# A change to a kernel

A Trainium2 kernel in Tile for eight cores. Each change is traced through the code before it is run; then its result is given, and at the end why.

## The inputs

From the reference program:

~~~python
kernel_name = 'mk_recurrent_d1_jaxref_r8_281d79'
~~~

The reference program's inputs, by name, type and shape, before any split over the cores:

~~~text
L0_attn_x: bfloat16 [16, 256, 128]
L0_attn_Wq: bfloat16 [128, 128]
L0_attn_Aq: bfloat16 [128, 8]
L0_attn_Bq: bfloat16 [8, 128]
L0_attn_Wk: bfloat16 [128, 128]
L0_attn_Ak: bfloat16 [128, 8]
L0_attn_Bk: bfloat16 [8, 128]
L0_attn_Wv: bfloat16 [128, 128]
L0_attn_Av: bfloat16 [128, 8]
L0_attn_Bv: bfloat16 [8, 128]
L0_attn_Wp: bfloat16 [128, 128]
L0_ffn_W1: bfloat16 [8, 128, 512]
L0_ffn_b1: bfloat16 [8, 512]
L0_ffn_W2: bfloat16 [8, 512, 128]
L0_ffn_b2: bfloat16 [8, 128]
L0_ffn_Wr: bfloat16 [128, 8]
L0_ffn_br: bfloat16 [8]
~~~

## The kernel

This version passes the check below.

~~~python
import contextlib
import numpy as np
import ml_dtypes
import concourse.bass as bass
import concourse.tile as tile
from concourse import mybir
from concourse.libnrt import PhysicalAddress, get_dma_mask_from_physical, logical_to_physical_core_id
BF = mybir.dt.bfloat16
F16 = mybir.dt.float16
F32 = mybir.dt.float32
ACTF = mybir.ActivationFunctionType
OP = mybir.AluOpType
AX = mybir.AxisListType
NEG = -1.0e30
MROW = 11
MSC = 64.0
CAP = 128
def input_shard_spec():
    return {"L0_attn_x": (("core_a", "core_b", "hbm"), None, None)}
def _bc(ap, axis, n):
    shape = list(ap.shape)
    shape[axis] = n
    return ap.broadcast_to(shape)
def _consts():
    ident = np.eye(128)
    k = np.arange(32)[:, None]
    c = np.arange(32)[None, :]
    u = np.arange(224)[None, :]
    tri1 = np.where((c > k) | (k == 31), NEG, 0.0)
    win1 = np.where(k == 31, u < 96, (u - 96 == k)).astype(np.float64)
    tri2 = np.where((k > c) | (k == 0), NEG, 0.0)
    win2 = np.where(k == 0, u >= 128, (u - 96 == k)).astype(np.float64)
    mc = np.tile(np.concatenate([tri1, tri2, win1, win2], axis=1), (4, 1))
    jt = np.zeros((128, 256))
    for p in range(128):
        if p % 32 in (8, 9, 10):
            jt[p] = np.arange(256)
        if p % 32 == MROW:
            jt[p] = MSC
    start = 2.0 ** (-(2.0 ** (-(4 - 3))))
    slopes = [np.float32(start * start**i) for i in range(16)]
    al = np.zeros((128, 4), np.float32)
    for g in range(4):
        for r in range(4):
            s = np.float32(slopes[4 * g + r])
            for k in range(3):
                part = np.float32(s.astype(ml_dtypes.bfloat16))
                al[32 * r + 8 + k, g] = -part
                s = np.float32(s - part)
    rank = np.tile(8.0 - np.arange(8), (128, 1))
    base = np.tile(float(CAP) * np.arange(8), (128, 1))
    before = np.arange(128)[:, None] < np.arange(128)[None, :]
    p = np.arange(128)[:, None]
    never = 1e6 * (p % 8 >= 4)
    lo = CAP * (p // 8 * 4 + p % 4) + never
    slot = np.concatenate([p + CAP * np.arange(8), lo, lo + CAP, 0 * p + CAP * np.arange(9)], axis=1)
    return (
        np.concatenate([ident, al, rank, base], axis=1).astype(ml_dtypes.bfloat16),
        np.concatenate([jt, mc, before], axis=1).astype(ml_dtypes.bfloat16),
        np.arange(8 * CAP)[None, :].astype(np.float16),
        slot.astype(np.float32),
    )
def kernel(tc, ins, outs):
    nc = tc.nc
    x_d = ins["L0_attn_x"]
    out = outs[0]
    ca_np, cb_np, ci_np, cs_np = _consts()
    ca_d = nc.inline_tensor(ca_np, name="ca")
    cb_d = nc.inline_tensor(cb_np, name="cb")
    ci_d = nc.inline_tensor(ci_np, name="ci")
    cs_d = nc.inline_tensor(cs_np, name="cs")
    with (
        tc.sbuf_pool(name="s", bufs=1) as s,
        tc.sbuf_pool(name="w", bufs=2) as w,
        tc.psum_pool(name="pa", bufs=2) as pa,
        tc.psum_pool(name="pf", bufs=1) as pf,
        tc.psum_pool(name="pg", bufs=1) as pg,
        tc.psum_pool(name="py", bufs=1) as py,
        tc.psum_pool(name="pm", bufs=1) as pm,
    ):
        x = s.tile([128, 2, 2, 128], BF, name="x")
        ca = s.tile([128, 148], BF, name="ca")
        cb = s.tile([128, 896], BF, name="cb")
        ci = s.tile([128, 8 * CAP], F16, name="ci")
        cs = s.tile([128, 19], F32, name="cs")
        la = s.tile([128, 2, 32], BF, name="la")
        lav = s.tile([128, 32], BF, name="lav")
        lb = s.tile([64, 128], BF, name="lb")
        lbv = s.tile([8, 128], BF, name="lbv")
        wqkv = s.tile([128, 3, 128], BF, name="wqkv")
        wp = s.tile([128, 128], BF, name="wp")
        wr = s.tile([128, 8], BF, name="wr")
        br = s.tile([128, 8], BF, name="br")
        b1 = s.tile([8, 512], BF, name="b1")
        bT = s.tile([128, 8, 4], BF, name="bT")
        nbT = s.tile([128, 8, 4], BF, name="nbT")
        cst = s.tile([128, 128], BF, name="cst")
        nots = s.tile([128, 512], F16, name="nots")
        w1 = s.tile([128, 8, 512], BF, name="w1")
        w2 = s.tile([128, 8, 4, 128], BF, name="w2")
        nc.vector.memset(la[:], 0.0)
        nc.vector.memset(lav[:], 0.0)
        with tc.manual_schedule(engines={mybir.EngineType.SP, mybir.EngineType.Activation}):
            A = [ins["L0_attn_A" + n] for n in "qkv"]
            B = [ins["L0_attn_B" + n] for n in "qkv"]
            W = [ins["L0_attn_W" + n] for n in "qkv"]
            nc.sync.dma_start(out=x[:], in_=x_d[:, :, :].rearrange("b (p c) d -> p b c d", c=2))
            nc.scalar.dma_start(out=ca[:], in_=ca_d[:, :])
            nc.gpsimd.dma_start(out=la[:, 0, 0:8], in_=A[0][:, :])
            nc.sync.dma_start(out=wqkv[:, 0], in_=W[0][:, :])
            nc.scalar.dma_start(out=la[:, 1, 0:8], in_=A[1][:, :])
            nc.sync.dma_start(out=wqkv[:, 1], in_=W[1][:, :])
            nc.scalar.dma_start(out=lav[:, 0:8], in_=A[2][:, :])
            nc.scalar.preload_act_table_set("natural_log_exp_and_others")
            for i in range(3):
                nc.gpsimd.dma_start(out=lb[32 * i : 32 * i + 8, :] if i < 2 else lbv[:], in_=B[i][:, :])
            nc.sync.dma_start(out=wqkv[:, 2], in_=W[2][:, :])
            nc.sync.dma_start(out=wr[:], in_=ins["L0_ffn_Wr"][:, :])
            nc.sync.dma_start(out=cb[:], in_=cb_d[:, :])
            nc.sync.dma_start(out=br[:], in_=_bc(ins["L0_ffn_br"][:].unsqueeze(0), 0, 128))
            nc.sync.dma_start(out=ci[:], in_=_bc(ci_d[:, :], 0, 128))
            nc.sync.dma_start(out=cs[:], in_=cs_d[:, :])
            nc.sync.dma_start(out=wp[:], in_=ins["L0_attn_Wp"][:, :])
            for h in range(2):
                es = slice(4 * h, 4 * h + 4)
                nc.sync.dma_start(out=w1[:, es], in_=ins["L0_ffn_W1"][es].rearrange("e d h -> d e h"))
                nc.sync.dma_start(out=w2[:, es], in_=ins["L0_ffn_W2"][es].rearrange("e (p c) d -> p e c d", c=4))
        ident = ca[:, 0:128]
        alb = ca[:, 128:132]
        rank = ca[:, 132:140]
        base = ca[:, 140:148]
        before = cb[:, 768:896]
        jt = cb[:, 0:256]
        tri = cb[:, 256:320].rearrange("p (m c) -> p m c", m=2)
        win = cb[:, 320:768].rearrange("p (m u) -> p m u", m=2)
        wz = s.tile([128, 512], BF, name="wz")
        ones = s.tile([128, 128], BF, name="ones")
        every = [s.tile([128, 7, 256], BF, name=f"every{b}") for b in range(2)]
        nc.vector.memset(wz[:], 0.0)
        eps = s.tile([128, 1], F32, name="eps")
        nc.vector.memset(eps[:], 1e-5)
        psel = s.tile([128, 16, 32], BF, name="psel")
        nc.vector.memset(psel[:], 0.0)
        nc.vector.memset(ones[:], 1.0)
        nc.vector.memset(every[0][:], 0.0)
        nc.vector.memset(every[1][:, 3:7], 0.0)
        nc.gpsimd.tensor_copy(psel[:, :, 0:8], ident.rearrange("p (h d) -> p h d", d=8))
        psel = psel[:].rearrange("p h d -> p (h d)")
        nm = [s.tile([128, 128], BF, name=f"nm{i}") for i in range(2)]
        v1 = s.tile([128, 4, 16, 9], F16, name="v1")
        pz = py.tile([128, 512], F32, name="pz", tag="y")
        def pre(n):
            for _ in range(n):
                nc.tensor.matmul(pz[:], wz[:, 0:128], wz[:], start=True, stop=True)
        pre(6)
        al = s.tile([128, 4], F32, name="al")
        st = s.tile([128, 4, 6], F32, name="st")
        mv = s.tile([128, 4, 2], F32, name="mv")
        ve = s.tile([128, 4], F32, name="ve")
        rstd = s.tile([128, 4], F32, name="rstd")
        xn = s.tile([128, 4, 128], F16, name="xn")
        xc = x[:].rearrange("p b c d -> p (b c) d")
        aT = s.tile([64, 128], BF, name="aT")
        aTv = s.tile([32, 128], BF, name="aTv")
        xT = s.tile([128, 4, 128], BF, name="xT")
        we = s.tile([128, 3, 128], F16, name="we")
        wqT = s.tile([128, 512], F16, name="wqT")
        wkT = s.tile([128, 512], F16, name="wkT")
        wvT = s.tile([128, 128], F16, name="wvT")
        xnT = s.tile([128, 2, 256], F16, name="xnT")
        xnT2 = xnT[:].rearrange("d b t -> d (b t)")
        wpT = s.tile([128, 128], BF, name="wpT")
        mcs = s.tile([128, 4, 8], F32, name="mcs")
        lgc = s.tile([128, 4, 8], F32, name="lgc")
        rls = s.tile([128, 5, 8], F32, name="rls")
        pavs = s.tile([128, 128], F32, name="pavs")
        lmx = s.tile([128, 4], F32, name="lmx")
        eqm = s.tile([128, 4, 8], F32, name="eqm")
        idx = s.tile([128, 4], BF, name="idx")
        oh = s.tile([128, 4, 8], BF, name="oh")
        pc = s.tile([128, 4, 8], F32, name="pc")
        sid = s.tile([128, 4], F32, name="sid")
        sidh = s.tile([128, 4], F16, name="sidh")
        sidb = s.tile([128, 512], F16, name="sidb")
        flag = s.tile([128, 1], mybir.dt.int32, name="flag")
        qT = [s.tile([128, 2, 256], F16, name=f"qT{g}") for g in range(4)]
        kT = [s.tile([128, 2, 256], F16, name=f"kT{g}") for g in range(4)]
        with tc.manual_schedule(
            engines={mybir.EngineType.PE, mybir.EngineType.DVE, mybir.EngineType.Activation, mybir.EngineType.Pool}
        ):
            for c in range(4):
                nc.vector.bn_stats(st[:, c], xc[:, c])
            for c in range(4):
                nc.vector.bn_aggr(mv[:, c], st[:, c])
            nc.scalar.activation(ve[:], mv[:, :, 1], ACTF.Ln, bias=eps[:])
            nc.scalar.activation(rstd[:], ve[:], ACTF.Exp, scale=-0.5)
            nc.vector.tensor_copy(al[:], alb)
            paT = pf.tile([64, 128], BF, name="paT", tag="f")
            nc.tensor.transpose(paT[:], la[:].rearrange("p n r -> p (n r)"), ident)
            nc.vector.tensor_scalar(aT[:], paT[:], 2.0, None, OP.mult)
            pt = pg.tile([128, 4, 128], BF, name="pt", tag="g")
            for c in range(4):
                nc.tensor.transpose(pt[:, c], xc[:, c], ident)
            nc.scalar.copy(xT[:], pt[:])
            pab = pa.tile([128, 2, 512], F32, name="pab", tag="a")
            pav = pm.tile([128, 192], F32, name="pav", tag="m")
            for i in range(2):
                nc.tensor.matmul(pab[:, i, 0:128], aT[32 * i : 32 * i + 8, :], lb[32 * i : 32 * i + 8, :], start=True, stop=True)
            paTv = pav[0:32, 128:192].bitcast(BF)
            nc.tensor.transpose(paTv, lav[:], ident)
            pre(1)
            nc.vector.tensor_tensor(we[:, 0:2], pab[:, :, 0:128], wqkv[:, 0:2], OP.add)
            pwq = pf.tile([128, 512], F32, name="pwq", tag="f")
            nc.tensor.matmul(pwq[:], we[:, 0], psel, start=True, stop=True)
            pwk = pg.tile([128, 512], F32, name="pwk", tag="g")
            nc.tensor.matmul(pwk[:], we[:, 1], psel, start=True, stop=True)
            prl = pa.tile([128, 2, 512], F32, name="prl", tag="a")
            rl = prl[:, 0, 0:40].rearrange("p (n e) -> p n e", e=8)
            for c in range(4):
                nc.tensor.matmul(rl[:, c], xT[:, c], wr[:], start=True, stop=True)
            nc.tensor.matmul(rl[:, 4], ones[:], wr[:], start=True, stop=True)
            for c in range(4):
                nc.vector.tensor_scalar(xn[:, c], xc[:, c], mv[:, c, 0:1], rstd[:, c : c + 1], OP.subtract, OP.mult)
            ptn0 = py.tile([128, 2, 128], F32, name="ptn0", tag="y")
            for c in range(2):
                nc.tensor.matmul(ptn0[:, c], xn[:, c], ident, start=True, stop=True)
            nc.scalar.activation(wqT[:], pwq[:], ACTF.Copy, scale=1.0 / np.sqrt(8.0))
            nc.vector.tensor_copy(wkT[:], pwk[:])
            for _ in range(2):
                nc.tensor.matmul(prl[:, 1], wz[:, 0:128], wz[:], start=True, stop=True)
            nc.scalar.copy(rls[:], rl)
            nc.scalar.copy(xnT[:, 0].rearrange("d (p c) -> d p c", c=2), ptn0[:].rearrange("d c p -> d p c"))
            nc.scalar.activation(aTv[:], paTv, ACTF.Copy, scale=2.0)
            nc.gpsimd.memset(v1[:], 1.0)
            nc.gpsimd.memset(every[1][:, 0:3], 0.0)
            for i in range(2):
                nc.gpsimd.memset(nm[i][:], 0.0)
            nc.gpsimd.memset(cst[:], 0.0)
            nc.gpsimd.memset(nots[:], 1.0)
            def qproj(g, bank, b0=0, b1=2):
                pq = bank[0].tile([128, 512], F32, name="pq", tag=bank[1])
                n = 256 * (b1 - b0)
                xs = xnT[:, b0:b1].rearrange("d b t -> d (b t)")
                nc.tensor.matmul(pq[:, 0:n], wqT[:, g * 128 : g * 128 + 128], xs, start=True, stop=True)
                nc.scalar.activation(
                    qT[g][:, b0:b1].rearrange("p b t -> p (b t)"), pq[:, 0:n], ACTF.Identity, bias=al[:, g : g + 1]
                )
            def kproj(g, bank, eng=None, b0=0, b1=2):
                pk = bank[0].tile([128, 512], F32, name="pk", tag=bank[1])
                n = 256 * (b1 - b0)
                xs = xnT[:, b0:b1].rearrange("d b t -> d (b t)")
                pkv = pk[:, 0:n].rearrange("p (b t) -> p b t", t=256)
                nc.tensor.matmul(pk[:, 0:n], wkT[:, g * 128 : g * 128 + 128], xs, start=True, stop=eng is not None)
                if eng is not None:
                    eng.tensor_tensor(kT[g][:, b0:b1], pkv, _bc(jt.unsqueeze(1), 1, b1 - b0), OP.add)
                else:
                    nc.tensor.matmul(pk[:, 0:n], ident, _bc(jt.unsqueeze(1), 1, b1 - b0), start=False, stop=True)
                    nc.scalar.copy(kT[g][:, b0:b1], pkv)
            qproj(0, (pf, "f"), 0, 1)
            kproj(0, (pg, "g"), nc.vector, 0, 1)
            ptn1 = py.tile([128, 2, 128], F32, name="ptn1", tag="y")
            for c in range(2):
                nc.tensor.matmul(ptn1[:, c], xn[:, 2 + c], ident, start=True, stop=True)
            nc.tensor.matmul(pav[:, 0:128], aTv[0:8, :], lbv[:], start=True, stop=True)
            nc.scalar.copy(pavs[:], pav[:, 0:128])
            nc.scalar.copy(xnT[:, 1].rearrange("d (p c) -> d p c", c=2), ptn1[:].rearrange("d c p -> d p c"))
            rankb = _bc(rank.unsqueeze(1), 1, 4)
            nc.gpsimd.tensor_tensor(mcs[:], _bc(mv[:, :, 0:1], 2, 8), _bc(rls[:, 4:5], 1, 4), OP.mult)
            nc.gpsimd.tensor_tensor(lgc[:], rls[:, 0:4], mcs[:], OP.subtract)
            nc.gpsimd.tensor_tensor(lgc[:], lgc[:], _bc(rstd[:].unsqueeze(2), 2, 8), OP.mult)
            nc.gpsimd.tensor_tensor(lgc[:], lgc[:], _bc(br[:].unsqueeze(1), 1, 4), OP.add)
            def top():
                nc.vector.tensor_reduce(lmx[:], lgc[:], axis=AX.X, op=OP.max)
            def ranks():
                nc.vector.tensor_tensor(eqm[:], lgc[:], _bc(lmx[:].unsqueeze(2), 2, 8), OP.is_equal)
                nc.vector.tensor_tensor(eqm[:], eqm[:], rankb, OP.mult)
            def first():
                nc.vector.tensor_reduce(idx[:], eqm[:], axis=AX.X, op=OP.max)
            def onehot():
                nc.vector.tensor_tensor(oh[:], rankb, _bc(idx[:].unsqueeze(2), 2, 8), OP.is_equal)
            nc.gpsimd.tensor_tensor(we[:, 2], pavs[:], wqkv[:, 2], OP.add)
        nc.sync.dma_start(out=bT[:], in_=ins["L0_ffn_b1"][:, :].rearrange("e (p c) -> p e c", c=4))
        nc.sync.dma_start(out=b1[:], in_=ins["L0_ffn_b1"][:, :])
        nc.gpsimd.tensor_scalar(nbT[:], bT[:], -1.0, None, OP.mult)
        nc.sync.dma_start(out=cst[32:40], in_=ins["L0_ffn_b2"][:, :])
        sel = s.tile([128, 4, 8 * CAP], F16, name="sel")
        selT = s.tile([128, 8, 512], F16, name="selT")
        xg = s.tile([128, 8 * CAP], F16, name="xg")
        Y = s.tile([128, 8, 128], BF, name="Y")
        yacc = {}
        b1v = b1[:].rearrange("e (p c) -> e p c", c=4)
        def positions():
            pp = pf.tile([128, 5, 8], F32, name="pp", tag="f")
            nc.tensor.matmul(pp[:, 0:4], before, oh[:], start=True, stop=False, skip_group_check=True)
            for k in range(1, 5):
                nc.tensor.matmul(pp[:, k:5], ones[:], oh[:, 0 : 5 - k], start=False, stop=k == 4, skip_group_check=True)
            return pp
        def slots(pp):
            nc.vector.scalar_tensor_tensor(
                pc[:], pp[:, 0:4], CAP - 2.0, _bc(base.unsqueeze(1), 1, 4), OP.min, OP.add
            )
            nc.vector.tensor_reduce(flag[:], pp[:, 4], axis=AX.X, op=OP.max)
            nc.vector.tensor_tensor(pc[:], pc[:], oh[:], OP.mult)
        def slot_ids():
            nc.vector.tensor_reduce(sid[:], pc[:], axis=AX.X, op=OP.add)
            nc.vector.tensor_copy(sidh[:], sid[:])
        def bcast_slots():
            ps = pf.tile([128, 2, 2, 128], F32, name="psid", tag="f")
            for c in range(4):
                nc.tensor.matmul(
                    ps[:, c // 2, c % 2], _bc(sidh[:, c : c + 1], 1, 128), ident, start=True, stop=True
                )
            nc.scalar.copy(sidb[:].rearrange("d (b p c) -> d b c p", b=2, c=2), ps[:])
        def vproj():
            ps = pg.tile([128, 4, 128], F32, name="pv", tag="g")
            for c in range(4):
                nc.tensor.matmul(ps[:, c], xnT2[:, c * 128 : c * 128 + 128], wvT[:], start=True, stop=True)
            nc.scalar.copy(v1[:, :, :, 0:8], ps[:].rearrange("p c (h d) -> p c h d", d=8))
        def select(c, h):
            cols = slice(512 * h, 512 * h + 512)
            nc.vector.tensor_scalar(sel[:, c, cols], ci[:, cols], sid[:, c : c + 1], None, OP.is_equal)
        def selectT(eng, e):
            eng.tensor_scalar(selT[:, e], sidb[:], cs[:, e : e + 1], None, OP.is_equal)
        def absent():
            lt = w.tile([16, 512], F16, name="lt", bufs=1)
            nc.gpsimd.tensor_scalar(lt[:], sidb[0:16], cs[0:16, 8:9], None, OP.is_lt)
            nc.gpsimd.tensor_scalar(nots[0:16], sidb[0:16], cs[0:16, 9:10], None, OP.is_ge)
            nc.gpsimd.tensor_tensor(nots[0:16], nots[0:16], lt[:], OP.add)
        def gather(h, cs_):
            if 0 in cs_:
                yacc["x"] = (pf, py)[h].tile([128, 512], F32, name="pxg", tag="fy"[h])
            ps = yacc["x"]
            cols = slice(512 * h, 512 * h + 512)
            for c in cs_:
                nc.tensor.matmul(ps[:], xn[:, c], sel[:, c, cols], start=c == 0, stop=c == 3)
            if 3 not in cs_:
                return
            nc.scalar.copy(xg[:, cols], ps[:])
        hs = {}
        def up(e):
            ps = pf.tile([128, 4, 128], F32, name="ph", tag="f")
            w1v = w1[:, e].rearrange("d (p c) -> d p c", c=4)
            for c in range(4):
                nc.tensor.matmul(ps[:, c], w1v[:, :, c], xg[:, CAP * e : CAP * e + CAP], start=True, stop=True)
            h = w.tile([128, 4, 128], BF, name="h", bufs=3)
            nc.scalar.copy(h[:, :, CAP - 1], bT[:, e])
            n = CAP - 1
            nc.vector.tensor_tensor(h[:, :, 0:n], ps[:, :, 0:n], _bc(nbT[:, e].unsqueeze(2), 2, n), OP.max)
            hs[e] = h
        def down(e):
            q, i = divmod(e, 4)
            if i == 0:
                yacc["g"] = pg.tile([128, 4, 128], F32, name="pY", tag="g")
            ps = yacc["g"]
            for c in range(4):
                nc.tensor.matmul(ps[:, i], hs[e][:, c], w2[:, e, c], start=c == 0, stop=c == 3)
            if i % 2 == 1:
                nc.scalar.copy(Y[:, e - 1 : e + 1], ps[:, i - 1 : i + 1])
            if i == 3:
                (nc.gpsimd if q else nc.sync).dma_start(
                    out=cst[8 * q : 8 * q + 8], in_=Y[CAP - 2 : CAP, 4 * q : 4 * q + 4],
                )
        def unsort(e):
            if e == 0:
                yacc["y"] = py.tile([128, 512], F32, name="yT", tag="y")
            nc.tensor.matmul(yacc["y"][:], Y[:, e], selT[:, e], start=e == 0, stop=False)
        def consts():
            nc.tensor.matmul(yacc["y"][:], cst[:], nots[:], start=False, stop=True)
        def dense():
            yT = yacc["y"]
            nc.tensor.matmul(yT[:], wz[:, 0:128], wz[:], start=True, stop=False, skip_group_check=True)
            with tc.For_i(0, 8) as e:
                ge = w.tile([128, 512], F16, name="ge", bufs=1)
                xm = w.tile([128, 512], F16, name="xm", bufs=1)
                lo, hi = cs[:, bass.ds(e + 10, 1)], cs[:, bass.ds(e + 11, 1)]
                nc.vector.tensor_scalar(ge[:], sidb[:], lo, None, OP.is_ge)
                nc.vector.scalar_tensor_tensor(ge[:], sidb[:], hi, ge[:], OP.is_lt, OP.mult)
                nc.vector.tensor_tensor(xm[:], ge[:], xnT2, OP.mult)
                w1v = w1[:, bass.ds(e, 1)].rearrange("d o (p c) -> d (o p) c", c=4)
                for c in range(4):
                    ps = pf.tile([128, 512], F32, name="phd", tag="f")
                    nc.tensor.matmul(ps[:], w1v[:, :, c], xm[:], start=True, stop=False)
                    nc.tensor.matmul(ps[:], b1v[:, :, c], _bc(ident[0:8, bass.ds(e, 1)], 1, 512), start=False, stop=True)
                    h = w.tile([128, 512], BF, name="hd", bufs=2)
                    nc.scalar.activation(h[:], ps[:], ACTF.Relu)
                    w2v = w2[:, bass.ds(e, 1), c].rearrange("d o p -> d (o p)")
                    nc.tensor.matmul(yT[:], w2v, h[:], start=False, stop=False, skip_group_check=True)
            nc.vector.memset(cst[0:16], 0.0)
            warm(12, pf)
        mx = [s.tile([128, 4, 4, 3], F32, name=f"mx{b}") for b in range(2)]
        def rows(n):
            b, m = divmod(n, 8)
            return b, m // 2, (m % 2) ^ (m // 4)
        def masks(S, k, r, m):
            rg = slice(32 * r, 32 * r + 32)
            for blk in range(4):
                dg = S[:, k].rearrange("p (n c) -> p n c", c=128)[:, 0:4:2, 32 * blk : 32 * blk + 32]
                yield dg, win[rg, m, 96 - 32 * blk : 224 - 32 * blk], _bc(tri[rg, m : m + 1], 1, 2)
        def s1(n):
            b, g, rr = rows(n)
            S = pa.tile([128, 2, 512], F32, name="S", tag="a")
            ops = []
            for k in range(2):
                r = 2 * rr + k
                q = qT[g][32 * r : 32 * r + MROW, b]
                kk = kT[g][32 * r : 32 * r + MROW, b]
                ops.append([
                    (S[:, k, 128:384], q[:, 128:256], kk[:, 0:256]),
                    (S[:, k, 0:128], q[:, 0:128], kk[:, 0:128]),
                    *masks(S, k, r, 0),
                ])
            return S, ops
        def emit(lists):
            for t, step in enumerate(zip(*lists)):
                for dst, lh, rh in step:
                    nc.tensor.matmul(dst, lh, rh, start=t == 0, stop=t == len(lists[0]) - 1, skip_group_check=True)
        def rowmax(n, S):
            b, g, rr = rows(n)
            nc.vector.tensor_reduce(
                mx[b][:, g, 2 * rr : 2 * rr + 2, :],
                S[:, :, 0:384].rearrange("p k (n c) -> p k n c", c=128),
                axis=AX.X,
                op=OP.max,
            )
        def fold(n):
            b, g, rr = rows(n)
            m = mx[b][:, g, 2 * rr : 2 * rr + 2]
            t = nm[n % 2][:].rearrange("p (r c) -> p r c", c=32)[:, 2 * rr : 2 * rr + 2]
            nc.vector.tensor_copy(t[:, :, 0], m[:, :, 0])
            nc.vector.tensor_tensor(t[:, :, 1], m[:, :, 1], m[:, :, 2], OP.max)
        mts = {}
        NDMA = 13
        N = 16
        sel2 = s.tile([128, 2], F16, name="sel2")
        for r in range(4):
            nc.gpsimd.tensor_scalar(
                sel2[32 * r : 32 * r + 32], ident[32 * r : 32 * r + 32, 32 * r : 32 * r + 2], MSC, None, OP.mult
            )
        def fold_b(n):
            b, g, rr = rows(n)
            if "m" not in yacc:
                yacc["m"] = pm.tile([128, 512], F32, name="mall", tag="m")
            if n == N - 1:
                yacc["t"] = pf.tile([128, 128], BF, name="pmT", tag="f")
            else:
                yacc["t"] = yacc["m"][:, 384:448].bitcast(BF)
            nc.tensor.transpose(yacc["t"][:], nm[n % 2][:], ident)
        def fold_c(n):
            b, g, rr = rows(n)
            ps = yacc["t"][:]
            mt = w.tile([128, 128], F16, name="mT", bufs=4)
            nc.scalar.activation(mt[:], ps, ACTF.Copy, scale=-1.0 / MSC)
            if n < NDMA:
                p0 = 64 * rr
                for q in range(2):
                    nc.sync.dma_start(
                        out=qT[g][p0 + MROW : p0 + MROW + 33 : 32, b, 128 * q : 128 * q + 128],
                        in_=mt[p0 + q : p0 + q + 33 : 32, :],
                    )
            else:
                mts[n] = mt
        o = s.tile([128, 2, 2, 128], BF, name="o")
        oT = s.tile([128, 2, 256], BF, name="oT")
        pend = {}
        po = {}
        def s2(n):
            b, g, rr = rows(n)
            S = pa.tile([128, 2, 512], F32, name="S", tag="a")
            hi = MROW + 1 if n < NDMA else MROW
            ops = []
            for k in range(2):
                r = 2 * rr + k
                q = qT[g][32 * r : 32 * r + hi, b]
                kk = kT[g][32 * r : 32 * r + hi, b]
                ops.append([
                    (S[:, k, 0:256], kk[:, 0:128], q[:, 0:256]),
                    (S[:, k, 256:384], kk[:, 128:256], q[:, 128:256]),
                    *masks(S, k, r, 1),
                ])
                if n >= NDMA:
                    rg = slice(32 * r, 32 * r + 32)
                    ops[-1] += [
                        (S[:, k, 0:128], _bc(sel2[rg, 0:1], 1, 128), mts[n][rg]),
                        (S[:, k, 128:384], _bc(sel2[rg, 1:2], 1, 128), _bc(mts[n][rg].unsqueeze(1), 1, 2)),
                    ]
            return S, ops
        def probs(n, S):
            P = w.tile([128, 2, 384], F16, name="P", bufs=3)
            nc.scalar.activation(P[:], S[:, :, 0:384], ACTF.Exp)
            pend[n] = P
        def pv(n):
            b, g, rr = rows(n)
            P = pend.pop(n)
            if n % 8 == 0:
                bank = pg.tile([128, 288], F32, name="po1", tag="g") if b else yacc["m"]
                po[b] = bank[:, 0:288].rearrange("p (q h d) -> p q h d", q=2, h=16)
            p = po[b]
            for k in range(2):
                hh = 4 * g + 2 * rr + k
                nc.tensor.matmul(p[:, 0, hh], P[:, k, 0:128], v1[:, 2 * b, hh], start=True, stop=True, skip_group_check=True)
                nc.tensor.matmul(p[:, 1, hh], P[:, k, 128:256], v1[:, 2 * b, hh], start=True, stop=False, skip_group_check=True)
                nc.tensor.matmul(p[:, 1, hh], P[:, k, 256:384], v1[:, 2 * b + 1, hh], start=False, stop=True, skip_group_check=True)
        def norm(b, h0, h1):
            p = po[b][:, :, h0:h1]
            rc = w.tile([128, 2, 16], F32, name="rc")
            r = rc[:, :, 0 : h1 - h0]
            nc.vector.reciprocal(r, p[:, :, :, 8])
            nc.vector.tensor_tensor(
                o[:, b].rearrange("p q (h d) -> p q h d", d=8)[:, :, h0:h1],
                p[:, :, :, 0:8],
                _bc(r.unsqueeze(3), 3, 8),
                OP.mult,
            )
        def norm_b(b):
            pt = pf.tile([128, 2, 128], BF, name="poT", tag="f")
            for qb in range(2):
                nc.tensor.transpose(pt[:, qb], o[:, b, qb], ident)
            nc.vector.tensor_copy(oT[:, b], pt[:].rearrange("d q t -> d (q t)"))
        th = s.tile([128, 512], F32, name="th")
        gT = s.tile([128, 2, 256], BF, name="gT")
        gt = s.tile([128, 2, 2, 128], BF, name="gt")
        def gate():
            yT = yacc["y"]
            nc.scalar.activation(th[:], yT[:], ACTF.Tanh, scale=0.5)
            nc.vector.scalar_tensor_tensor(gT[:].rearrange("d b t -> d (b t)"), th[:], 1.0, yT[:], OP.add, OP.mult)
        def gate_b():
            pt = py.tile([128, 2, 2, 128], BF, name="pgt", tag="y")
            for b in range(2):
                gv = gT[:, b].rearrange("d (p c) -> d p c", c=2)
                for c in range(2):
                    nc.tensor.transpose(pt[:, b, c], gv[:, :, c], ident)
            nc.vector.tensor_copy(gt[:], pt[:])
        res = s.tile([128, 2, 2, 128], BF, name="res")
        def final(b):
            ps = pf.tile([128, 2, 128], F32, name="pao", tag="f")
            ov = oT[:, b].rearrange("d (p c) -> d p c", c=2)
            for c in range(2):
                nc.tensor.matmul(ps[:, c], ov[:, :, c], wpT[:], start=True, stop=True)
            t = w.tile([128, 2, 128], BF, name="t")
            nc.vector.tensor_tensor(t[:], ps[:], gt[:, b], OP.mult)
            nc.vector.tensor_tensor(res[:, b], t[:], x[:, b], OP.add)
        def send(cc, b):
            for arm in tc.SwitchCoreId([mybir.EngineType.Pool], n=256):
                base = arm.logical - arm.logical % 8
                rank_ = arm.logical % 8
                phys0 = logical_to_physical_core_id(base, arm.node_id_4) % 128
                if rank_ == 0:
                    inc = 0
                    for r in range(1, 8):
                        ph = logical_to_physical_core_id(base + r, arm.node_id_4) % 128
                        inc += bin(get_dma_mask_from_physical(ph, phys0)).count("1")
                    if b == 0:
                        cc.wait_entry_barrier(synchronizes=[e[:] for e in every])
                    cc.wait_inc(cc.sems[b], inc, acquire=[every[b][:]])
                else:
                    me = int(arm) % 128
                    pa0 = PhysicalAddress.from_phys(phys0)
                    cc.remote_dma(
                        every[b][:, rank_ - 1],
                        res[:, b].rearrange("p c d -> p (c d)"),
                        remote_sem=cc.sems[b],
                        pid=pa0.pnc,
                        routing_id=pa0.rid,
                        dma_engine_mask=get_dma_mask_from_physical(me, phys0),
                    )
        SK = 4
        def warm(n, pool=None):
            tag = "y" if pool is None else "f" if pool is pf else "m"
            pz = (pool or py).tile([128, 512], F32, name="pzw", tag=tag)
            for _ in range(n):
                nc.tensor.matmul(pz[:], wz[:, 0:128], wz[:], start=True, stop=True)
        UNSORT = {8: (0,), 9: (1,), 10: (2,), 11: (3,), 12: (4,), 13: (5,), 14: (6, 7)}
        ENG = {mybir.EngineType.PE, mybir.EngineType.DVE, mybir.EngineType.Activation, mybir.EngineType.Pool}
        with tc.collective(replica_groups=[list(range(8))], shared_outs=[e[:] for e in every], sems=2) as cc:
            with contextlib.ExitStack() as part:
                part.enter_context(tc.manual_schedule(engines=ENG))
                for i in range(N):
                    j = i - SK
                    if i == 1:
                        Sa = S_1
                    else:
                        Sa, ops = s1(i)
                        Sb = None
                        if j >= 0:
                            Sb, ops2 = s2(j)
                            ops = ops + ops2
                        emit(ops)
                    if i == 0:
                        S_1, ops = s1(1)
                        emit(ops)
                        qproj(1, (py, "y"), 0, 1)
                        kproj(1, (pg, "g"), None, 0, 1)
                        nc.scalar.preload_act_table_set("exp_and_others")
                    if i == 2:
                        pp = positions()
                    rowmax(i, Sa)
                    if 5 <= i < 13:
                        up(i - 5)
                    if j >= 0:
                        probs(j, Sb)
                    if j >= 1 and i != 13:
                        for n in (8, 9) if i == 14 else (j - 1,):
                            pv(n)
                    if i >= 1:
                        fold_b(i - 1)
                    if i == 0:
                        top()
                    if i == 1:
                        first()
                    if i == 2:
                        slots(pp)
                        slot_ids()
                        select(0, 0)
                    if i == 3:
                        select(2, 0)
                    fold(i)
                    if i == 0:
                        ranks()
                    if i == 1:
                        onehot()
                    if i >= 1:
                        fold_c(i - 1)
                    if i == 1:
                        qproj(0, (py, "y"), 1, 2)
                        kproj(0, (pg, "g"), None, 1, 2)
                        pwv = py.tile([128, 512], F32, name="pwv", tag="y")
                        nc.tensor.matmul(pwv[:, 0:128], we[:, 2], ident, start=True, stop=True)
                        pwp = pwv[:, 128:192].bitcast(BF)
                        nc.tensor.transpose(pwp, wp[:], ident)
                        nc.scalar.copy(wvT[:], pwv[:, 0:128])
                        nc.scalar.activation(wpT[:], pwp, ACTF.Copy, scale=0.5)
                    if i == 2:
                        select(1, 0)
                        qproj(2, (py, "y"))
                        kproj(2, (pg, "g"))
                    if i == 3:
                        select(3, 0)
                        bcast_slots()
                        qproj(3, (py, "y"))
                        kproj(3, (pg, "g"))
                        for e in range(8):
                            selectT(nc.gpsimd, e)
                        absent()
                    if i == 4:
                        gather(0, (0, 1, 2, 3))
                        vproj()
                        select(0, 1)
                        select(1, 1)
                    if i == 5:
                        qproj(1, (py, "y"), 1, 2)
                        kproj(1, (pg, "g"), None, 1, 2)
                        select(2, 1)
                    if i == 6:
                        select(3, 1)
                    if 5 <= i < 8:
                        gather(1, ((0, 1), (2,), (3,))[i - 5])
                    if i == 8:
                        over = nc.values_load(flag[0:1, 0:1])
                    for e in UNSORT.get(i, ()):
                        unsort(e)
                    if 6 <= i < 14:
                        down(i - 6)
                    if i == 14:
                        part.close()
                        with tc.If(over >= CAP - 1):
                            dense()
                        part.enter_context(tc.manual_schedule(engines=ENG))
                    if i == 15:
                        consts()
                        warm(1, pf)
                        norm(0, 0, 16)
                        gate()
                for n in range(12, N):
                    Sn, ops = s2(n)
                    emit(ops)
                    if n == 12:
                        fold_b(15)
                    probs(n, Sn)
                    if n == 12:
                        fold_c(15)
                    if n == 13:
                        pv(11)
                        norm(1, 0, 8)
                    if n == 14:
                        norm_b(0)
                        pv(12)
                gate_b()
                pv(13)
                final(0)
                pv(14)
                warm(2, pm)
                pv(15)
                norm(1, 8, 16)
                norm_b(1)
                final(1)
            for b in range(2):
                send(cc, b)
        orow = out[:, :, :].rearrange("b (p c) d -> p b (c d)", c=2)
        nc.sync.dma_start(out=orow[:, 0:1], in_=res[:, 0:1].rearrange("p b c d -> p b (c d)"))
        nc.sync.dma_start(out=orow[:, 2:16:2], in_=every[0][:])
        nc.scalar.dma_start(out=orow[:, 1:2], in_=res[:, 1:2].rearrange("p b c d -> p b (c d)"))
        nc.scalar.dma_start(out=orow[:, 3:9:2], in_=every[1][:, 0:3])
        nc.sync.dma_start(out=orow[:, 9:16:2], in_=every[1][:, 3:7])
~~~

## The check

Each version is built for the chip and then run in the instruction-level simulator with its race detector on. The run must end, and the outputs must be finite and agree with the reference within bounds. A version can fail by a data race, a semaphore race, a deadlock, NaN or inf, wrong values, a read of memory that it has not written, or a refusal by the build. The simulator fills memory that was never written with NaN and refuses most reads of bytes that still belong to an earlier tile. Tile gives a tile its slot at its first write; tiles of one tag take their slots in the order in which the code first writes them, while other ready work may be reordered; a deadlock over slots is found when the kernel is built. The race detector takes semaphore waits and drains, with what follows from them, as order. Queue order serves between TensorE's matmuls and transposes, except in the row-tile case below; on another engine it does not order a compute instruction's write after an earlier compute instruction's read, whatever the distance. It also counts as data races, when nothing orders them, two engines on one PSUM bank and 32-partition quadrant, reads included; two matmuls from different row tiles of one tiling mode into one bank and quadrant; and two Pool instructions in which different Q7 cores both read or both write the same 16 partitions, the cores being counted from each operand's start partition. A wait on an engine's compute instruction covers its earlier compute instructions. Most reads of SBUF or PSUM bytes last written under another tensor's name are refused, padding included.

## Change 1, to the kernel above

~~~diff
--- before.py
+++ after.py
@@ -201,9 +201,9 @@
             pt = pg.tile([128, 4, 128], BF, name="pt", tag="g")
             for c in range(4):
                 nc.tensor.transpose(pt[:, c], xc[:, c], ident)
-            nc.scalar.copy(xT[:], pt[:])
+            nc.scalar.preload_act_table_set("exp_and_others")
             pab = pa.tile([128, 2, 512], F32, name="pab", tag="a")
-            pav = pm.tile([128, 192], F32, name="pav", tag="m")
+            pav = py.tile([128, 192], F32, name="pav", tag="y")
             for i in range(2):
                 nc.tensor.matmul(pab[:, i, 0:128], aT[32 * i : 32 * i + 8, :], lb[32 * i : 32 * i + 8, :], start=True, stop=True)
             paTv = pav[0:32, 128:192].bitcast(BF)
@@ -212,24 +212,21 @@
             nc.vector.tensor_tensor(we[:, 0:2], pab[:, :, 0:128], wqkv[:, 0:2], OP.add)
             pwq = pf.tile([128, 512], F32, name="pwq", tag="f")
             nc.tensor.matmul(pwq[:], we[:, 0], psel, start=True, stop=True)
-            pwk = pg.tile([128, 512], F32, name="pwk", tag="g")
+            pwk = pm.tile([128, 512], F32, name="pwk", tag="m")
             nc.tensor.matmul(pwk[:], we[:, 1], psel, start=True, stop=True)
             prl = pa.tile([128, 2, 512], F32, name="prl", tag="a")
             rl = prl[:, 0, 0:40].rearrange("p (n e) -> p n e", e=8)
             for c in range(4):
-                nc.tensor.matmul(rl[:, c], xT[:, c], wr[:], start=True, stop=True)
-            nc.tensor.matmul(rl[:, 4], ones[:], wr[:], start=True, stop=True)
-            for c in range(4):
                 nc.vector.tensor_scalar(xn[:, c], xc[:, c], mv[:, c, 0:1], rstd[:, c : c + 1], OP.subtract, OP.mult)
-            ptn0 = py.tile([128, 2, 128], F32, name="ptn0", tag="y")
+            ptn0 = pf.tile([128, 2, 128], F32, name="ptn0", tag="f")
             for c in range(2):
                 nc.tensor.matmul(ptn0[:, c], xn[:, c], ident, start=True, stop=True)
             nc.scalar.activation(wqT[:], pwq[:], ACTF.Copy, scale=1.0 / np.sqrt(8.0))
             nc.vector.tensor_copy(wkT[:], pwk[:])
             for _ in range(2):
                 nc.tensor.matmul(prl[:, 1], wz[:, 0:128], wz[:], start=True, stop=True)
-            nc.scalar.copy(rls[:], rl)
             nc.scalar.copy(xnT[:, 0].rearrange("d (p c) -> d p c", c=2), ptn0[:].rearrange("d c p -> d p c"))
+            nc.scalar.copy(xT[:], pt[:])
             nc.scalar.activation(aTv[:], paTv, ACTF.Copy, scale=2.0)
             nc.gpsimd.memset(v1[:], 1.0)
             nc.gpsimd.memset(every[1][:, 0:3], 0.0)
@@ -257,12 +254,16 @@
                     nc.tensor.matmul(pk[:, 0:n], ident, _bc(jt.unsqueeze(1), 1, b1 - b0), start=False, stop=True)
                     nc.scalar.copy(kT[g][:, b0:b1], pkv)
             qproj(0, (pf, "f"), 0, 1)
-            kproj(0, (pg, "g"), nc.vector, 0, 1)
+            kproj(0, (pm, "m"), nc.vector, 0, 1)
+            nc.tensor.matmul(pav[:, 0:128], aTv[0:8, :], lbv[:], start=True, stop=True)
+            for c in range(4):
+                nc.tensor.matmul(rl[:, c], xT[:, c], wr[:], start=True, stop=True)
+            nc.tensor.matmul(rl[:, 4], ones[:], wr[:], start=True, stop=True)
+            nc.scalar.copy(rls[:], rl)
+            nc.scalar.copy(pavs[:], pav[:, 0:128])
             ptn1 = py.tile([128, 2, 128], F32, name="ptn1", tag="y")
             for c in range(2):
                 nc.tensor.matmul(ptn1[:, c], xn[:, 2 + c], ident, start=True, stop=True)
-            nc.tensor.matmul(pav[:, 0:128], aTv[0:8, :], lbv[:], start=True, stop=True)
-            nc.scalar.copy(pavs[:], pav[:, 0:128])
             nc.scalar.copy(xnT[:, 1].rearrange("d (p c) -> d p c", c=2), ptn1[:].rearrange("d c p -> d p c"))
             rankb = _bc(rank.unsqueeze(1), 1, 4)
             nc.gpsimd.tensor_tensor(mcs[:], _bc(mv[:, :, 0:1], 2, 8), _bc(rls[:, 4:5], 1, 4), OP.mult)
@@ -590,51 +591,45 @@
                         emit(ops)
                         qproj(1, (py, "y"), 0, 1)
                         kproj(1, (pg, "g"), None, 0, 1)
-                        nc.scalar.preload_act_table_set("exp_and_others")
-                    if i == 2:
-                        pp = positions()
                     rowmax(i, Sa)
                     if 5 <= i < 13:
                         up(i - 5)
                     if j >= 0:
                         probs(j, Sb)
-                    if j >= 1 and i != 13:
-                        for n in (8, 9) if i == 14 else (j - 1,):
+                    if j >= 2 and i != 13:
+                        for n in {6: (0, 1), 14: (8, 9)}.get(i, (j - 1,)):
                             pv(n)
                     if i >= 1:
                         fold_b(i - 1)
+                    if i == 1 or i == 2:
+                        qproj(i - 1, (py, "y"), 1, 2)
+                        kproj(i - 1, (pg, "g"), None, 1, 2)
+                    if i == 2:
+                        pp = positions()
                     if i == 0:
                         top()
                     if i == 1:
                         first()
                     if i == 2:
                         slots(pp)
-                        slot_ids()
-                        select(0, 0)
-                    if i == 3:
-                        select(2, 0)
                     fold(i)
                     if i == 0:
                         ranks()
                     if i == 1:
                         onehot()
+                    if i == 2:
+                        slot_ids()
+                        select(0, 0)
+                        select(1, 0)
+                    if i == 3:
+                        select(2, 0)
+                        select(3, 0)
                     if i >= 1:
                         fold_c(i - 1)
-                    if i == 1:
-                        qproj(0, (py, "y"), 1, 2)
-                        kproj(0, (pg, "g"), None, 1, 2)
-                        pwv = py.tile([128, 512], F32, name="pwv", tag="y")
-                        nc.tensor.matmul(pwv[:, 0:128], we[:, 2], ident, start=True, stop=True)
-                        pwp = pwv[:, 128:192].bitcast(BF)
-                        nc.tensor.transpose(pwp, wp[:], ident)
-                        nc.scalar.copy(wvT[:], pwv[:, 0:128])
-                        nc.scalar.activation(wpT[:], pwp, ACTF.Copy, scale=0.5)
                     if i == 2:
-                        select(1, 0)
                         qproj(2, (py, "y"))
                         kproj(2, (pg, "g"))
                     if i == 3:
-                        select(3, 0)
                         bcast_slots()
                         qproj(3, (py, "y"))
                         kproj(3, (pg, "g"))
@@ -643,12 +638,16 @@
                         absent()
                     if i == 4:
                         gather(0, (0, 1, 2, 3))
-                        vproj()
                         select(0, 1)
                         select(1, 1)
+                        pwv = py.tile([128, 512], F32, name="pwv", tag="y")
+                        nc.tensor.matmul(pwv[:, 0:128], we[:, 2], ident, start=True, stop=True)
+                        pwp = pwv[:, 128:192].bitcast(BF)
+                        nc.tensor.transpose(pwp, wp[:], ident)
+                        nc.scalar.copy(wvT[:], pwv[:, 0:128])
+                        nc.scalar.activation(wpT[:], pwp, ACTF.Copy, scale=0.5)
                     if i == 5:
-                        qproj(1, (py, "y"), 1, 2)
-                        kproj(1, (pg, "g"), None, 1, 2)
+                        vproj()
                         select(2, 1)
                     if i == 6:
                         select(3, 1)
~~~

### Trace

1. The hunks in order.
   - Hunk 1: `nc.scalar.copy(xT[:], pt[:])` gives way to `preload_act_table_set("exp_and_others")`. `pav` moves from pool `pm`, tag "m", to pool `py`, tag "y".
   - Hunk 2: `pwk` moves from `pg`/"g" to `pm`/"m". The five `rl` matmuls and the `rls` copy leave. `ptn0` moves from `py`/"y" to `pf`/"f". The `xT` copy comes back after the first `xnT` copy.
   - Hunk 3: `kproj(0)` uses `pm`/"m". The `pav[:, 0:128]` matmul, the `rl` matmuls and the `rls` and `pavs` copies now precede `ptn1`.
   - Hunk 4: the later preload goes; `positions`, the second-half `qproj`/`kproj` of groups 0 and 1, and the selects move; `pv(0)` is deferred to i=6; `pwv` moves to i=4.
   - Hunk 5: `vproj` moves to i=5, and the group 1 projection leaves i=5.

2. Preload: `Ln` and `Exp` for `rstd` stand before it on Activation. What follows is Copy, Identity, Exp and, in `gate`, Tanh. The Trainium skill lists exp and tanh in `exp_and_others`, with copy and identity as filler in every set. This move does no harm.

3. `pt` now holds the one "g" slot until the late `xT` copy. Which "g" tile comes next? `pwk` and the first `pk` have gone to "m", so it is the `pk` of `kproj(1, ..., 0, 1)` at i=0. The `xT` copy waits only for the transposes and earlier Activation work. No cycle here.

4. Tag "m", one slot: `pwk`, then `pk` of `kproj(0)`, then `yacc["m"]` at the first `fold_b`. `pwk` is last read by `nc.vector.tensor_copy(wkT[:], pwk[:])`, which needs only the `pwk` matmul. `pk` is read by the DVE add into `kT[0]`. Each last access precedes the next first write.

5. Tag "f": `paT`, `pwq`, `ptn0`, then `pq` of `qproj(0)`. `ptn0`'s first matmul waits for the `wqT` activation that reads `pwq`. That activation depends only on the `pwq` matmul and on earlier Activation instructions, none of which needs `ptn0`. `pq` then waits for the `xnT[:, 0]` copy, which follows `wqT`. It resolves.

6. Tag "y", `py` with `bufs=1`: one slot. The tile created first is `pz`, with `def pre(n)` issuing `nc.tensor.matmul(pz[:], wz[:, 0:128], wz[:], start=True, stop=True)`. `pre(6)` writes it six times before the manual block. Are there later accesses of `pz`? One: `pre(1)`, inside the manual block. The printed order between hunks 1 and 2, which the diff leaves alone, is

   `paTv = pav[0:32, 128:192].bitcast(BF)`
   `nc.tensor.transpose(paTv, lav[:], ident)`
   `pre(1)`

   Before the change, `pav` was in "m", so the transpose had no claim on the "y" slot, and the first "y" tile after `pz` was `ptn0`, whose first write stands after `pre(1)`.

7. Now the transpose into `paTv` is `pav`'s first write, and `pav` is a "y" tile. A tile gets its slot at its first write, so this transpose needs the only "y" slot, which `pz` owns. `pz` is released after all its accessors: seven matmuls, the seventh being the one in `pre(1)`. So the transpose waits for that seventh matmul.

8. Can the seventh matmul go ahead of the transpose? Both are TensorE instructions within `tc.manual_schedule(engines={mybir.EngineType.PE, ...})`, so the written PE order stands: paTv transpose first, `pre(1)` after it. The Trainium skill also states that TensorE matmuls start and complete in program order, and a transpose is a matmul in transpose mode. The cycle: the `paTv` transpose needs `pz`'s release, the release needs `pre(1)`, `pre(1)` stands behind the transpose. Could a second slot break it? `tc.psum_pool(name="py", bufs=1)` gives one, and `pav` names no `bufs`. Could `pav` be the same tile as `pz`? No, it is a separate `.tile` call. Nothing conditional stands in the way; every build meets it.

9. Continuing past it. `ptn1` takes "y" after `pav`: the matmul into `pav[:, 0:128]` and the `pavs` copy now come before `ptn1`, so that handover is in order. In "a", `prl` is freed after the `rls` copy, before `s1(1)` needs its slot.

10. The `P` tiles have `bufs=3`. `probs` for 0, 1 and 2 run at i=4, 5 and 6, and at i=6 `pv(0)` and `pv(1)` follow `probs(2)`; three live tiles fit. At i=7 `pv(2)` runs after `probs(3)`, which reuses the slot of P 0, already consumed. The middle trip i=10 takes `pv(5)`. At i=13 none, at i=14 `pv(8)` and `pv(9)`, as before.

11. `wvT` is written at i=4 and read by `vproj` at i=5, which fills `v1` before the first `pv` at i=6. The second half of `qT[1]`/`kT[1]` is produced at i=2, before `s1(10)` reads it. `wpT` is written at i=4, long before `final`. `positions` at i=2 follows `onehot` at i=1, and `slot_ids` still precedes `select(0, 0)`.

12. Gather at i=5 to 7 holds "y" through `pxg`; `pwv` is finished at i=4 and no other "y" tile starts between. `unsort(0)` at i=8 follows the `xg` copy at i=7.

13. Weighing: the later moves close. The move of `pav` into "y" makes a cycle between slot ownership and TensorE order that is certain on every schedule and is met while the kernel is being built, before any simulated value or race could appear. The forecast is a deadlock over the "y" slot.

Verdict before the run: it deadlocks (chance of passing: 4 in 100).

### Result

The version deadlocked.

~~~text
concourse.bass_interp.DeadlockException: Deadlock detected!
Tile pav_244 (needed by I-247, InstMatmult from kernel.py::210) is waiting for a slot of tag 'y' of pool 'py' (bufs=1); all of that tag's slots are held by pz_178.
If the tiles on a line above must be live at the same time, raise bufs= for their tag or give some of them another tag.
Core 0, ins I-248, InstMatmult from kernel.py::154 deadlocked waiting for instruction I-247, InstMatmult from kernel.py::210 to start in instruction I-248
Core 0, ins I-251, InstMatmult from kernel.py::214 deadlocked waiting for instruction I-248, InstMatmult from kernel.py::154 to start in instruction I-251
Core 0, ins I-253, InstMatmult from kernel.py::216 deadlocked waiting for instruction I-251, InstMatmult from kernel.py::214 to start in instruction I-253
Core 0, ins I-260, InstMatmult from kernel.py::223 deadlocked waiting for instruction I-251, InstMatmult from kernel.py::214 to start in instruction I-260
Core 0, ins I-260, InstMatmult from kernel.py::223 deadlocked waiting for instruction I-253, InstMatmult from kernel.py::216 to start in instruction I-260
Core 0, ins I-261, InstMatmult from kernel.py::223 deadlocked waiting for instruction I-260, InstMatmult from kernel.py::223 to start in instruction I-261
Core 0, ins I-261, InstMatmult from kernel.py::223 deadlocked waiting for instruction I-251, InstMatmult from kernel.py::214 to start in instruction I-261
Core 0, ins I-262, InstActivation from kernel.py::224 deadlocked waiting for instruction I-251, InstMatmult from kernel.py::214 to complete in instruction I-262
Core 0, ins I-263, InstTensorCopy from kernel.py::225 deadlocked waiting for instruction I-253, InstMatmult from kernel.py::216 to complete in instruction I-263
Core 0, ins I-264, InstMatmult from kernel.py::227 deadlocked waiting for instruction I-261, InstMatmult from concourse/kernel
~~~

## Trying a fix

Steps 6 to 8 found it: pav_244's slot is requested by I-247, the paTv transpose, while pz_178 awaits I-248, the pre(1) matmul queued behind I-247. The message's last line is cut. The repair must put pz's last write before pav's first and keep pav in "y".

~~~diff
--- before.py
+++ after.py
@@ -208,6 +208,6 @@
                 nc.tensor.matmul(pab[:, i, 0:128], aT[32 * i : 32 * i + 8, :], lb[32 * i : 32 * i + 8, :], start=True, stop=True)
             paTv = pav[0:32, 128:192].bitcast(BF)
+            pre(1)
             nc.tensor.transpose(paTv, lav[:], ident)
-            pre(1)
             nc.vector.tensor_tensor(we[:, 0:2], pab[:, :, 0:128], wqkv[:, 0:2], OP.add)
             pwq = pf.tile([128, 512], F32, name="pwq", tag="f")
~~~

With pre(1) first, pz has no access left when the transpose asks for the "y" slot, so pav can take it; ptn1 follows only after the pavs copy. The swap adds no tile and changes no value. Recounting tags "m", "f", "g" and "a", the three P tiles, and the moved pwv and vproj finds no second cycle. The remaining risk is a fault in the many moved lines that the build's deadlock hid. Chance of passing: 90 in 100.

The patched version passed the check.

The run confirms that the swap removes the deadlock and that the rest of the change passes with it; no hunk was tested alone, and the patched version was not run on a chip. The patch cures the fault and keeps the whole change, all seven matmuls into `pz` included. It gives up only the filler's place after the transpose. Aiming that filler at a new tile of tag "m", which is free there until `pwk`, should also serve, though it was not run. Tag "g" would not: `pt` holds its slot until the late `xT` copy, which stands on Activation behind copies that need matmuls after the filler.

## Why change 1 failed

A tile takes its slot at its first write, as the check's text says, and Tile frees it only after the last accessor of the tile that holds it. With one slot and a fixed TensorE order, every TensorE access of the holder must stand before the newcomer's first write, and its accesses on other engines must not wait for that write or for anything behind it. Before the change `pav` was in "m", and `ptn0`, the next "y" tile, was first written after `pre(1)`.

On a chip. The build stops while the instructions are being ordered, so no program exists and nothing reaches a chip.

The trace in hindsight. The forecast was right, by the true cause. Steps 6 to 8 decided it and hold.

Step 2's list of what follows the preload is incomplete: `dense` also runs `ACTF.Relu`. The Trainium skill's page on ScalarE activation LUTs puts relu in `exp_and_others` too, so the step's conclusion stands.

The first result shows that this cycle stops the build. The closings in steps 2 to 5 and 9 to 12 could not be tested there; the patched version keeps those moves and passed as a whole.

To carry over. When a tile moves to another one-slot tag, list every access of the tile that holds that slot, helper calls such as `pre` included, and check that those on the engine of the newcomer's first write stand before it in the fixed order, and that those on other engines wait for nothing at or behind it.
